# Image and text transformer with attention, routed experts and quantised feed-forward

A Trainium2 kernel in raw Bass, and a series of changes to it. Each change is traced through the code, then its result is given.

The kernel embeds 32 samples of 114 tokens into `H`, then `attention`, `experts` and `quant_ffn` update `H` in place and the last of them sends it to `out`. Work goes in 16 pairs of samples: `run_slots` emits slot 0, a hardware loop of seven trips with two slots each, and slot 15. TensorE fills PSUM banks, ScalarE applies Silu, Exp and copies, GPSIMD computes the norm roots and gates, and VectorE does the norms, products, rounding and residual adds. Ordering is by semaphores, and most of the counts in the slots come from `p.val(a, c)`, which is a times the pair number plus c. The Trainium skill (PSUM — Partial Sum Buffer) calls the ScalarE, VectorE and GpSimd queues strict FIFO and says that an engine-attached increment fires on completion, so a count raised by a later vector operation covers the earlier ones.

## The inputs

The reference program's inputs, by name, type and shape:

~~~text
x: float32 [32, 3, 96, 96]
x_txt: int32 [32, 77]
L0_tok_W: float32 [256, 768]
L0_tok_b: float32 [256]
L0_tok_pos_embedding: float32 [1, 37, 256]
L0_tok_cls_token: float32 [1, 1, 256]
L0_txt_embeddings: float32 [50257, 256]
L0_attn_w_attn: float32 [768, 256]
L0_attn_b_attn: float32 [768]
L0_attn_w_proj: float32 [256, 256]
L0_attn_b_proj: float32 [256]
L0_ffn_hasher_w: float32 [32, 256]
L0_ffn_keys: float32 [64, 32]
L0_ffn_values_down: float32 [64, 256, 32]
L0_ffn_values_up: float32 [64, 32, 256]
L0_ffn_scale: float32 [1]
L1_attn_w_q: float32 [16, 64, 256]
L1_attn_w_k: float32 [16, 64, 256]
L1_attn_w_v: float32 [16, 64, 256]
L1_attn_w_o: float32 [1024, 256]
L1_ffn_clip_x: float32 [1]
L1_ffn_clip_down: float32 [1]
L1_ffn_w_gate: float32 [704, 256]
L1_ffn_w_up: float32 [704, 256]
L1_ffn_w_down: float32 [256, 704]
~~~

## The kernel

This version passes the check below. Parts that the changes do not touch are left out, as marked.

~~~python
from contextlib import ExitStack
import concourse.bass as bass
from concourse import mybir
ALU = mybir.AluOpType
ACT = mybir.ActivationFunctionType
AX = mybir.AxisListType
F32 = mybir.dt.float32
BF16 = mybir.dt.bfloat16
I32 = mybir.dt.int32
U32 = mybir.dt.uint32
P = 128
B = 32
S = 114
NIMG = 37
NTXT = 77
D = 256
KC = D // P
PAIR = 2 * S
NPAIR = B // 2
HEADS = 16
UNITS = 8
QCOLS = 4 * S
MASKED = -1.0e30
EPS = 1.0e-5
TOK_K = 768 // P
TOK_G = 3
EXPERTS = 64
EDIM = 32
ETILES = EXPERTS * EDIM // P
TOPK = 4
INNER = 704
ITILES = (INNER + P - 1) // P
IROWS = [min(P, INNER - P * m) for m in range(ITILES)]
QMAX = 127.0
ROUND = 12582912.0
E_CONST = 2.718281828459045
class Pair:
    def __init__(self, p0, i=None):
        self.p0, self.i = p0, i
        self.first = i is None and p0 == 0
        self.last = i is None and p0 == NPAIR - 1
    def val(self, a, c):
        n = a * self.p0 + c
        return n if self.i is None else self.i * (2 * a) + n
    def shift(self, n):
        return Pair(self.p0 + n, self.i)
def run_slots(eng, slot):
    slot(Pair(0))
    with eng.Fori(0, (NPAIR - 2) // 2) as i:
        slot(Pair(1, i))
        slot(Pair(2, i))
    slot(Pair(NPAIR - 1))
def rows_of(H, p, s):
    b = p.val(2, s)
    if isinstance(b, int):
        return H[0:S, b, :]
    return H[0:S, bass.ds(b, 1), :].rearrange("p a d -> p (a d)")
class Banks:
    def __init__(self, front, first, middle, last):
        self.front, self.first, self.middle, self.last = front, first, middle, last
    def uses(self, p):
        return self.front if p is None else self.first if p.first else self.last if p.last else self.middle
    def at(self, p, use):
# ... lines 64 to 73 left out
        return whole % 2, whole // 2 if p.i is None else p.i * a + whole // 2
    def step(self, p, t):
        return [u for at, u in self.uses(p) if at == t]
def consts_on_chip(nc, sb, sem):
# ... lines 78 to 109 left out
def after_constants(eng, c):
    eng.wait_ge(c["made"], 1)
class Norm:
# ... lines 113 to 120 left out
    def moments(self, dve, q):
        for s in range(2):
            dve.bn_stats(self.stats[0:S, s, :], rows_of(self.H, q, s)).then_inc(self.stats_done, 1)
    def wait_moments(self, dve, q):
        dve.wait_ge(self.stats_done, q.val(2, 2))
    def aggregate(self, dve, q):
        for s in range(2):
            dve.bn_aggr(self.mv[0:S, s, :], self.stats[0:S, s, :]).then_inc(self.mv_done, 1)
    def root(self, pool, q):
        pool.wait_ge(self.mv_done, q.val(2, 2))
        pool.tensor_tensor(self.vareps[0:S, :], self.mv[0:S, :, 1], self.c["eps"][0:S, :], ALU.add).then_inc(self.vareps_done, 1)
        pool.wait_ge(self.vareps_done, q.val(1, 1))
        pool.tensor_tensor(self.rstd[0:S, :], self.vareps[0:S, :], self.c["neghalf"][0:S, :],
                           ALU.pow).then_inc(self.rstd_done, 1)
    def rows(self, dve, q, dst, ready):
        dve.wait_ge(self.rstd_done, q.val(1, 1))
        for s in range(2):
            dve.tensor_scalar(dst(s), rows_of(self.H, q, s), self.mv[0:S, s, 0:1], self.rstd[0:S, s:s + 1],
                              ALU.subtract, ALU.mult).then_inc(ready, 1)
def attention(nc, name, H, c, w, HD, sb, psum, sem):
    ident, identb, mask, ones = c["ident"], c["identb"], c["mask"], c["ones"]
    ROW = 32 if HD == 16 else 64
    HPT = P // ROW
    QT = HEADS // HPT
    VN = HEADS * HD
    KO = VN // P
    VW = HD + 1
    bias = HD == 16
    SCALE = float(HD) ** -0.5
# ... lines 150 to 154 left out
    E = [sb(name + f"E{k}", [P, 4, S], F32) for k in range(4)]
# ... lines 156 to 169 left out
    VH = [(s, h) for s in range(2) for h in range(max(1, VN // 512))] if VN > D else [(None, 0)]
    OC = [(a, min(a + 4, KO)) for a in range(0, KO, 4)]
# ... lines 172 to 179 left out
    END = Pair(NPAIR)
# ... lines 181 to 200 left out
    with block:
# ... lines 202 to 230 left out
            def weigh(p, u):
                k, s, r = u % 2, u // 4, u % 4
                if u == 0:
                    for x in VH[-2:]:
                        wait_copied(pe, before(p), ("v", *x))
                pe.wait_ge(pT_done, p.val(8, u + 1))
                if not (p.first and u < 2):
                    pe.wait_ge(on_done, p.val(8, u - 1))
                for i in range(4):
                    tile, row = head_place(i, r)
                    m = pe.matmul(psO[k][0:S, i * VW:(i + 1) * VW], pT[k][0:S, i, :],
                                  v[p.p0 % 2][s][0:S, HPT * tile + row // ROW, :], start=True, stop=True)
                m.then_inc(pv_done, 1)
# ... lines 244 to 313 left out
        def _(act):
# ... lines 315 to 350 left out
            def exps(p, u):
                act.wait_ge(sub_done, p.val(8, u + 1))
                e = E[u % 4][0:S].rearrange("p a k -> p (a k)")
                act.activation(e, e, ACT.Exp, scale=SCALE).then_inc(exp_done, 1)
            for q in w["loaded"]:
                act.wait_ge(q, 16)
            for _, use in banks.front:
                copy_out(None, use, Pair(0))
            def slot(p):
                for t in range(UNITS):
                    exps(p, t)
                    for use in banks.step(p, t):
                        copy_out(p, use, whose(p, use))
                    if t >= 2:
                        pT_copy(p, t - 2)
                    elif not p.first:
                        pT_copy(p.shift(-1), t + 6)
# ... lines 368 to 374 left out
        def _(pool):
            norm.root(pool, Pair(0))
            def slot(p):
                if not p.last:
                    norm.root(pool, p.shift(1))
            run_slots(pool, slot)
        @block.vector
        def _(dve):
            def rows(p, q):
                if p is not None:
                    k, n = bank_of(before(p), ("xT",))
                    dve.wait_ge(filled[k], n + 1)
                norm.rows(dve, q, lambda s: xn[0:S, s, :], xn_done)
# ... lines 388 to 406 left out
            def residual(p, use, q):
                k, n = bank_of(p, use)
                dve.wait_ge(filled[k], n + 1)
                h = rows_of(H, q, use[1])
                dve.tensor_tensor(h, psM[k][0:S, 0:D], h, ALU.add).then_inc(copied[k], 1)
            for k in range(2):
                for s in range(2):
                    dve.memset(v[k][s][0:S, :, HD:VW], 1.0).then_inc(ones_done, 1)
            norm.moments(dve, Pair(0))
            norm.wait_moments(dve, Pair(0))
            norm.aggregate(dve, Pair(0))
            rows(None, Pair(0))
            def slot(p):
                for t in range(UNITS):
                    if t == 2 and not p.last:
                        rows(p, p.shift(1))
                    if t == 1 and not p.last:
                        norm.wait_moments(dve, p.shift(1))
                    scores(p, t)
                    if t == 0 and not p.last:
                        norm.moments(dve, p.shift(1))
                    if t == 1 and not p.last:
                        norm.aggregate(dve, p.shift(1))
                    for use in banks.step(p, t):
                        if use[0] == "proj":
                            residual(p, use, whose(p, use))
                    if t >= 3:
                        normalise(p, t - 3)
                    elif not p.first:
                        normalise(p.shift(-1), t + 5)
            run_slots(dve, slot)
            last = Pair(NPAIR - 1)
            for t in range(3):
                normalise(last, t + 5)
            for _, use in after:
                if use[0] == "proj":
                    residual(END, use, last)
def experts(nc, name, H, c, w, sb, psum, sem):
    ident, identb, sel = c["ident"], c["identb"], c["sel"]
    norm = Norm(name, c, H, sb, sem)
    xn = [sb(name + f"xn{k}", [P, 2, D], F32) for k in range(2)]
    xT = [sb(name + f"xT{k}", [P, KC, 2, S], F32) for k in range(2)]
    hT = sb(name + "hT", [EDIM, 2, S], F32)
    sim = sb(name + "sim", [P, 2, EXPERTS], F32)
    top = sb(name + "top", [P, 2, 8], F32)
    at = sb(name + "at", [P, 2, 8], U32)
    atf = sb(name + "atf", [P, 2, 8], F32)
    diff = sb(name + "diff", [P, 2, TOPK], F32)
    ew = sb(name + "ew", [P, 2, TOPK], F32)
    esum = sb(name + "esum", [P, 2, 1], F32)
    erecip = sb(name + "erecip", [P, 2, 1], F32)
    gate = sb(name + "gate", [P, 2, TOPK], F32)
    hit = sb(name + "hit", [P, 2, EXPERTS, TOPK], F32)
    wrow = sb(name + "wrow", [P, 2, EXPERTS], F32)
    wparts = sb(name + "wparts", [P, 2, 2, EXPERTS], BF16)
    wT = [sb(name + f"wT{k}", [P, 2, S], BF16) for k in range(2)]
    act_s = [sb(name + f"silu{k}", [P, 2, S], F32) for k in range(2)]
    hid = [sb(name + f"hid{k}", [P, 2, S], F32) for k in range(4)]
    step = [sb(name + f"step{s}", [P, D], F32) for s in range(2)]
    psD = [psum(name + f"psD{k}", [P, 512], F32) for k in range(2)]
    psW = [psum(name + f"psW{k}", [P, 512], F32) for k in range(2)]
    psU = [psum(name + f"psU{k}", [P, 512], F32) for k in range(2)]
    psM = [psum(name + f"psM{k}", [P, 512], F32) for k in range(2)]
    xn_done, down_done, spread_done, silu_done, hid_done, up_done, h_step, h_done = (sem(name + n) for n in (
        "xn_done", "down_done", "spread_done", "silu_done", "hid_done", "up_done", "h_step", "h_done"))
    top_done, at_done, pool_step, gate_done, gates_read, w_step, wparts_done = (sem(name + n) for n in (
        "top_done", "at_done", "pool_step", "gate_done", "gates_read", "w_step", "wparts_done"))
    filled = [sem(name + f"filled{k}") for k in range(2)]
    copied = [sem(name + f"copied{k}") for k in range(2)]
    front = [(3, ("xT",)), (5, ("hash",)), (7, ("sim",)), (14, ("wT",))]
    banks = Banks(front, front, front, [])
    NT = ETILES
    def before(p):
        return None if p.first else p.shift(-1)
# ... lines 481 to 484 left out
    with block:
        @block.tensor
        def _(pe):
            def shared(p, use, q):
                k, n = banks.at(p, use)
                bank = psM[k]
                if not isinstance(n, int) or n > 0:
                    pe.wait_ge(copied[k], n)
                if use[0] == "xT":
                    pe.wait_ge(xn_done, q.val(2, 2))
                    for kc in range(KC):
                        for s in range(2):
                            m = pe.transpose(bank[:, (2 * kc + s) * S:(2 * kc + s + 1) * S],
                                             xn[q.p0 % 2][0:S, s, kc * P:(kc + 1) * P], ident[0:S, 0:S])
                elif use[0] == "hash":
                    wait_copied(pe, p, ("xT",))
                    for kc in range(KC):
                        m = pe.matmul(bank[0:EDIM, 0:PAIR], w["hash"][:, kc, :],
                                      xT[q.p0 % 2][:, kc].rearrange("p s k -> p (s k)"), start=(kc == 0), stop=(kc == KC - 1))
                elif use[0] == "sim":
                    wait_copied(pe, p, ("hash",))
# ... lines 506 to 530 left out
            def up(p, j):
                if j == 0 and not p.first:
                    pe.wait_ge(h_step, p.val(2, 0))
                pe.wait_ge(hid_done, p.val(NT, j + 1))
                for s in range(2):
# ... lines 536 to 542 left out
            def slot(p):
                for t in range(NT):
                    down(p, t)
                    for use in banks.step(p, t):
                        shared(p, use, p.shift(1))
                    if t >= 2:
                        up(p, t - 2)
                    elif not p.first:
                        up(p.shift(-1), t + NT - 2)
# ... lines 552 to 555 left out
        def _(act):
            def copy_out(p, use, q):
                if use[0] == "sim":
                    return
                k, n = banks.at(p, use)
                act.wait_ge(filled[k], n + 1)
                if use[0] == "xT":
                    m = act.activation(xT[q.p0 % 2][:].rearrange("p c s k -> p (c s k)"), psM[k][:, 0:2 * PAIR], ACT.Copy)
                elif use[0] == "hash":
                    m = act.activation(hT[:].rearrange("p s k -> p (s k)"), psM[k][0:EDIM, 0:PAIR], ACT.Copy)
                else:
                    m = act.activation(wT[q.p0 % 2][:].rearrange("p s k -> p (s k)"),
                                       psM[k][:, :].bitcast(BF16)[:, 0:PAIR], ACT.Copy)
                m.then_inc(copied[k], 1)
            def silu(p, j):
                act.wait_ge(down_done, p.val(NT, j + 1))
                if not (p.first and j < 2):
                    act.wait_ge(hid_done, p.val(NT, j - 1))
                act.activation(act_s[j % 2][:].rearrange("p s k -> p (s k)"), psD[j % 2][:, 0:PAIR],
                               ACT.Silu).then_inc(silu_done, 1)
            for _, use in banks.front:
                copy_out(None, use, Pair(0))
            def slot(p):
                for t in range(NT):
                    silu(p, t)
                    for use in banks.step(p, t):
                        copy_out(p, use, p.shift(1))
            run_slots(act, slot)
        @block.gpsimd
        def _(pool):
            def gates(q):
                pool.wait_ge(top_done, q.val(2, 2))
                if not q.first:
                    pool.wait_ge(gates_read, q.val(4, 0))
                pool.tensor_tensor(diff[0:S], top[0:S, :, 0:TOPK], top[0:S, :, 0:1].to_broadcast([S, 2, TOPK]),
                                   ALU.subtract).then_inc(pool_step, 1)
                pool.wait_ge(pool_step, q.val(5, 1))
                pool.tensor_tensor(ew[0:S], c["e"][0:S, :].rearrange("p (s k) -> p s k", s=2), diff[0:S],
                                   ALU.pow).then_inc(pool_step, 1)
                pool.wait_ge(pool_step, q.val(5, 2))
                pool.tensor_tensor(diff[0:S, :, 0:2], ew[0:S, :, 0:2], ew[0:S, :, 2:4], ALU.add).then_inc(pool_step, 1)
                pool.wait_ge(pool_step, q.val(5, 3))
                pool.tensor_tensor(esum[0:S], diff[0:S, :, 0:1], diff[0:S, :, 1:2], ALU.add).then_inc(pool_step, 1)
                pool.wait_ge(pool_step, q.val(5, 4))
                pool.tensor_tensor(erecip[0:S], esum[0:S], c["minus1"][0:S, :].unsqueeze(2), ALU.pow).then_inc(pool_step, 1)
                pool.wait_ge(at_done, q.val(2, 2))
                pool.wait_ge(pool_step, q.val(5, 5))
                pool.tensor_tensor(gate[0:S], ew[0:S], erecip[0:S].to_broadcast([S, 2, TOPK]), ALU.mult).then_inc(gate_done, 1)
                pool.tensor_copy(atf[0:S], at[0:S]).then_inc(gate_done, 1)
            norm.root(pool, Pair(0))
            gates(Pair(0))
            def slot(p):
                if not p.last:
                    norm.root(pool, p.shift(1))
                    gates(p.shift(1))
            run_slots(pool, slot)
        @block.vector
        def _(dve):
            def rows(p, q):
                norm.rows(dve, q, lambda s: xn[q.p0 % 2][0:S, s, :], xn_done)
            def find_top(p, q):
                k, n = banks.at(p, ("sim",))
# ... lines 618 to 627 left out
            def spread_gates(q):
# ... lines 629 to 638 left out
                dve.wait_ge(gates_read, q.val(4, 4))
                dve.tensor_reduce(wrow[0:S], hit[0:S], AX.X, ALU.add).then_inc(w_step, 1)
                dve.wait_ge(w_step, q.val(2, 1))
                dve.tensor_copy(wparts[0:S, :, 0, :], wrow[0:S]).then_inc(w_step, 1)
                dve.wait_ge(w_step, q.val(2, 2))
                for s in range(2):
                    dve.tensor_tensor(wparts[0:S, s, 1, :], wrow[0:S, s, :], wparts[0:S, s, 0, :],
                                      ALU.subtract).then_inc(wparts_done, 1)
            def weigh(p, j):
                k = j % 2
                dve.wait_ge(spread_done, p.val(NT, j + 1))
                dve.wait_ge(silu_done, p.val(NT, j + 1))
                if not (p.first and j < 4):
                    dve.wait_ge(up_done, p.val(NT, j - 3))
                dve.tensor_tensor(hid[j % 4][:].rearrange("p s k -> p (s k)"), act_s[k][:].rearrange("p s k -> p (s k)"),
                                  psW[k][:, 0:PAIR], ALU.mult).then_inc(hid_done, 1)
            def residual(p):
                dve.wait_ge(up_done, p.val(NT, NT))
                for s in range(2):
                    dve.scalar_tensor_tensor(step[s][0:S, :], psU[s][0:S, 0:D], w["scale"][0:S, 0:1], xn[p.p0 % 2][0:S, s, :],
                                             ALU.mult, ALU.add).then_inc(h_step, 1)
                dve.wait_ge(h_step, p.val(2, 2))
                for s in range(2):
                    h = rows_of(H, p, s)
                    dve.tensor_tensor(h, h, step[s][0:S, :], ALU.add).then_inc(h_done, 1)
            for q in w["loaded"]:
                dve.wait_ge(q, 16)
            norm.moments(dve, Pair(0))
            norm.wait_moments(dve, Pair(0))
            norm.aggregate(dve, Pair(0))
            rows(None, Pair(0))
            find_top(None, Pair(0))
            spread_gates(Pair(0))
            def slot(p):
                for t in range(NT):
                    if t == 1 and not p.last:
                        norm.wait_moments(dve, p.shift(1))
                    if t == 2 and not p.first:
                        dve.wait_ge(h_done, p.val(2, 0))
                    weigh(p, t)
                    if t == 1 and not p.first:
                        residual(p.shift(-1))
                    if not p.last:
                        if t == 0:
                            norm.moments(dve, p.shift(1))
                        if t == 1:
                            norm.aggregate(dve, p.shift(1))
                        if t == 2:
                            rows(p, p.shift(1))
                        if t == 7:
                            find_top(p, p.shift(1))
                        if t == 12:
                            spread_gates(p.shift(1))
            run_slots(dve, slot)
            residual(Pair(NPAIR - 1))
def quant_ffn(nc, name, H, c, w, out, sb, psum, sem):
    ident, identb = c["ident"], c["identb"]
    block_sems = {}
    norm = Norm(name, c, H, sb, sem)
    xs = sb(name + "xs", [P, B, D], F32)
    wrange = sb(name + "wrange", [P, 2 * ITILES + KC], F32)
# ... lines 700 to 718 left out
    aq = [sb(name + f"aq{k}", [P, ITILES, S], BF16) for k in range(2)]
    step = [xr[:, k, :] for k in range(2)]
    bank = [psum(name + f"ps{k}", [P, 512], F32) for k in range(8)]
    chain = sem(name + "weights_step")
    w_filled, w_copied = sem(name + "w_filled"), sem(name + "w_copied")
    xs_done, xabs_done = sem(name + "xs_done"), sem(name + "xabs_done")
    gmax_done, sig_step, sig_done = sem(name + "gmax_done"), sem(name + "sig_step"), sem(name + "sig_done")
    diag_done, spread_done = sem(name + "diag_done"), sem(name + "spread_done")
    xr_done, xq_done, xT_filled, xT_copied = (sem(name + n) for n in ("xr_done", "xq_done", "xT_filled", "xT_copied"))
    gu_done, sg_done, a_done, aabs_done = (sem(name + n) for n in ("gu_done", "sg_done", "a_done", "aabs_done"))
    ar_done, aq_step, aq_done, down_done, step_done, h_done, out_done = (sem(name + n) for n in (
        "ar_done", "aq_step", "aq_done", "down_done", "step_done", "h_done", "out_done"))
    NROWT = 2 * ITILES + KC
    tiles = [(w["gate"][0:IROWS[m], m, :], IROWS[m], D) for m in range(ITILES)]
# ... lines 733 to 737 left out
    with nc.Block() as block:
        @block.gpsimd
        def _(pool):
            norm.root(pool, Pair(0))
            def slot(p):
                if not p.last:
                    norm.root(pool, p.shift(1))
            run_slots(pool, slot)
            for k in range(2):
                pool.tensor_scalar(sig[:, k, 0:1], w["clip"][:, k:k + 1], -1.0, None, ALU.mult).then_inc(sig_step, 1)
            pool.wait_ge(sig_step, 2)
            pool.tensor_tensor(sig[:, :, 1:2], c["e"][:, 0:2].unsqueeze(2), sig[:, :, 0:1], ALU.pow).then_inc(sig_step, 1)
            pool.wait_ge(sig_step, 3)
            pool.tensor_scalar(sig[:, :, 2:3], sig[:, :, 1:2], 1.0, None, ALU.add).then_inc(sig_done, 1)
        @block.vector
        def _(dve):
            for q in w["loaded"]:
                dve.wait_ge(q, 16)
            n = 0
            dve.memset(wrange[:], 1.0).then_inc(chain, 1)
            n += 1
            dve.wait_ge(chain, n)
            for k, (src, r, width) in enumerate(tiles):
                dve.tensor_reduce(wrange[0:r, k:k + 1], src, AX.X, ALU.max, apply_absolute_value=True).then_inc(chain, 1)
                n += 1
            dve.wait_ge(chain, n)
            dve.tensor_scalar(wscale[:], wrange[:], 1.0 / QMAX, None, ALU.mult).then_inc(chain, 1)
            n += 1
            dve.wait_ge(chain, n)
            dve.reciprocal(wrecip[:], wscale[:]).then_inc(chain, 1)
            n += 1
            dve.wait_ge(chain, n)
            for k, (src, r, width) in enumerate(tiles):
                dve.wait_ge(chain, n)
                dve.tensor_scalar(rounded[0:r, 0:width], src, wrecip[0:r, k:k + 1], ROUND, ALU.mult, ALU.add).then_inc(chain, 1)
                n += 1
                dve.wait_ge(chain, n)
                if k >= 2:
                    dve.wait_ge(w_filled, k - 1)
                dve.tensor_scalar(gq[k % 2][0:r, 0:width], rounded[0:r, 0:width], ROUND, None,
                                  ALU.subtract).then_inc(chain, 1)
                n += 1
            norm.moments(dve, Pair(0))
            norm.wait_moments(dve, Pair(0))
            norm.aggregate(dve, Pair(0))
            def slot(p):
                norm.rows(dve, p, lambda s: rows_of(xs, p, s), xs_done)
                if not p.last:
                    norm.moments(dve, p.shift(1))
                    norm.wait_moments(dve, p.shift(1))
                dve.wait_ge(xs_done, p.val(2, 2))
                b = p.val(2, 0)
                both = xs[0:S, bass.ds(b, 2), :] if not isinstance(b, int) else xs[0:S, b:b + 2, :]
                col = p.val(1, 0)
                dst = xabs[0:S, bass.ds(col, 1)] if not isinstance(col, int) else xabs[0:S, col:col + 1]
                dve.tensor_reduce(dst, both, AX.XY, ALU.max, apply_absolute_value=True).then_inc(xabs_done, 1)
                if not p.last:
                    norm.aggregate(dve, p.shift(1))
            run_slots(dve, slot)
        @block.tensor
        def _(pe):
            for k, (src, r, width) in enumerate(tiles):
                pe.wait_ge(chain, 1 + NROWT + 2 + 2 * (k + 1))
                if k >= 2:
                    pe.wait_ge(w_copied, k - 1)
                o = bank[k % 2][:, :].bitcast(BF16)
                for j in range((width + P - 1) // P):
                    cols = min(P, width - j * P)
                    m = pe.transpose(o[0:cols, j * P:j * P + r], gq[k % 2][0:r, j * P:j * P + cols], identb[0:r, 0:r])
                m.then_inc(w_filled, 1)
        @block.scalar
        def _(act):
            for k, (src, r, width) in enumerate(tiles):
                act.wait_ge(w_filled, k + 1)
                o = bank[k % 2][:, :].bitcast(BF16)
                if k < 2 * ITILES:
                    which, m = k // ITILES, k % ITILES
                    x = act.activation(guT[:, which, :, m * P:m * P + r],
                                       o[:, 0:KC * P].rearrange("p (c r) -> p c r", r=P)[:, :, 0:r], ACT.Copy)
                else:
                    half = k - 2 * ITILES
                    full = INNER // P
                    act.activation(dT[:, 0:full, half * P:(half + 1) * P],
                                   o[:, 0:full * P].rearrange("p (c r) -> p c r", r=P), ACT.Copy)
                    x = act.activation(dT[0:IROWS[-1], full, half * P:(half + 1) * P],
                                       o[0:IROWS[-1], full * P:(full + 1) * P], ACT.Copy)
                x.then_inc(w_copied, 1)
    step_sem = sem(name + "scale_step")
    gcol = sb(name + "gcol", [P, 2], F32)
    gtmp = sb(name + "gtmp", [P, 2], F32)
    sigma = sb(name + "sigma", [P, 2], F32)
    qs = sb(name + "qs", [P, 2], F32)
    qr = sb(name + "qr", [P, 2], F32)
    def global_scale(k, parts, npart):
        with nc.Block() as block:
            base = 6 * k
            @block.vector
            def _(dve):
                dve.memset(gcol[:, k:k + 1], 0.0).then_inc(step_sem, 1)
                dve.wait_ge(step_sem, base + 1)
                dve.tensor_reduce(gcol[0:npart, k:k + 1], parts, AX.XY, ALU.max).then_inc(step_sem, 1)
                dve.reciprocal(sigma[:, k:k + 1], sig[:, k, 2:3]).then_inc(step_sem, 1)
                dve.wait_ge(gmax_done, k + 1)
                dve.wait_ge(step_sem, base + 3)
                dve.tensor_scalar(qs[:, k:k + 1], gtmp[:, k:k + 1], sigma[:, k:k + 1], 1.0 / QMAX, ALU.mult,
                                  ALU.mult).then_inc(step_sem, 1)
                dve.wait_ge(step_sem, base + 4)
                dve.reciprocal(qr[:, k:k + 1], qs[:, k:k + 1]).then_inc(step_sem, 1)
                if k == 0:
                    dve.tensor_scalar(gsc[:], wscale[:, 0:2 * ITILES], qs[:, 0:1], None, ALU.mult).then_inc(step_sem, 1)
                else:
                    for h in range(KC):
                        dve.tensor_scalar(diag[:, h, :], ident[:], wscale[:, 2 * ITILES + h:2 * ITILES + h + 1],
                                          qs[:, 1:2], ALU.mult, ALU.mult).then_inc(diag_done, 1)
                    dve.wait_ge(spread_done, 1)
                    dve.tensor_copy(downscale[:], bank[0][:, 0:D]).then_inc(step_sem, 1)
            @block.gpsimd
            def _(pool):
                pool.wait_ge(step_sem, base + 2)
                pool.partition_all_reduce(gtmp[:, k:k + 1], gcol[:, k:k + 1], P,
                                          bass.bass_isa.ReduceOp.max).then_inc(gmax_done, 1)
            @block.tensor
            def _(pe):
                if k == 1:
                    pe.wait_ge(diag_done, KC)
                    pe.matmul(bank[0][:, 0:D], c["ones"][:, :], diag[:].rearrange("p h k -> p (h k)"), start=True,
                              stop=True).then_inc(spread_done, 1)
    global_scale(0, xabs[0:S, :].unsqueeze(1), S)
    with nc.Block() as block:
        M = ITILES
        @block.vector
        def _(dve):
            def quantize(q):
                b = q.val(2, 0)
                x = xs[0:S, bass.ds(b, 2), :] if not isinstance(b, int) else xs[0:S, b:b + 2, :]
                dve.tensor_scalar(x, x, qr[0:S, 0:1], QMAX, ALU.mult, ALU.min).then_inc(xr_done, 1)
                dve.wait_ge(xr_done, q.val(2, 1))
                if not q.first:
                    dve.wait_ge(xq_done, q.val(1, 0))
                dve.tensor_scalar(xr[0:S], x, -QMAX - 1.0, ROUND, ALU.max, ALU.add).then_inc(xr_done, 1)
                if not (q.first or q.p0 == 1 and q.i is None):
                    dve.wait_ge(xT_filled, q.val(1, -1))
                dve.wait_ge(xr_done, q.val(2, 2))
                dve.tensor_scalar(xq[q.p0 % 2][0:S], xr[0:S], ROUND, None, ALU.subtract).then_inc(xq_done, 1)
            def product(p, m):
                r, k = IROWS[m], m % 2
                dve.wait_ge(sg_done, p.val(M, m + 1))
                dve.scalar_tensor_tensor(a[0:r, m, columns(p)], bank[3 + (p.p0 * M + m) % 4][0:r, PAIR:2 * PAIR],
                                         gsc[0:r, ITILES + m:ITILES + m + 1], sg[k][0:r].rearrange("p s k -> p (s k)"),
                                         ALU.mult, ALU.mult).then_inc(a_done, 1)
            def absmax(p):
                dve.wait_ge(a_done, p.val(M, M))
                full = INNER // P
                n = p.val(1, 0)
                cell = bass.ds(n, 1) if not isinstance(n, int) else slice(n, n + 1)
                dve.tensor_reduce(aabs[:, 0, cell], a[:, 0:full, columns(p)], AX.XY, ALU.max,
                                  apply_absolute_value=True).then_inc(aabs_done, 1)
                r = IROWS[-1]
                dve.tensor_reduce(aabs[0:r, 1, cell], a[0:r, full, columns(p)], AX.X, ALU.max,
                                  apply_absolute_value=True).then_inc(aabs_done, 1)
            dve.memset(aabs[:], 0.0).then_inc(aabs_done, 1)
            dve.wait_ge(aabs_done, 1)
            quantize(Pair(0))
            def slot(p):
                for m in range(M):
                    product(p, m)
                    if m == 1 and not p.last:
                        quantize(p.shift(1))
                    if m == 2 and not p.first:
                        absmax(p.shift(-1))
            run_slots(dve, slot)
            absmax(Pair(NPAIR - 1))
        @block.tensor
        def _(pe):
            def turn(q):
                k = q.p0 % 2
                pe.wait_ge(xq_done, q.val(1, 1))
                if not (q.first or q.p0 == 1 and q.i is None):
                    pe.wait_ge(xT_copied, q.val(1, -1))
                o = bank[k][:, :].bitcast(BF16)
                for kc in range(KC):
                    for s in range(2):
                        m = pe.transpose(o[:, (2 * kc + s) * S:(2 * kc + s + 1) * S], xq[k][0:S, s, kc * P:(kc + 1) * P],
                                         identb[0:S, 0:S])
                m.then_inc(xT_filled, 1)
            def gate_up(p, m):
                r = IROWS[m]
                if m == 0:
                    pe.wait_ge(xT_copied, p.val(1, 1))
                if not (p.first and m < 4):
                    pe.wait_ge(a_done, p.val(M, m - 3))
                for which in range(2):
                    for kc in range(KC):
                        x = pe.matmul(bank[3 + (p.p0 * M + m) % 4][0:r, which * PAIR:(which + 1) * PAIR],
                                      guT[:, which, kc, m * P:m * P + r],
                                      xqT[p.p0 % 2][:, kc].rearrange("p s k -> p (s k)"), start=(kc == 0), stop=(kc == KC - 1))
                x.then_inc(gu_done, 1)
            turn(Pair(0))
            def slot(p):
                for m in range(M):
                    gate_up(p, m)
                    if m == 3 and not p.last:
                        turn(p.shift(1))
            run_slots(pe, slot)
        @block.scalar
        def _(act):
            def copy_out(q):
                k = q.p0 % 2
                act.wait_ge(xT_filled, q.val(1, 1))
                act.activation(xqT[k][:].rearrange("p c s k -> p (c s k)"), bank[k][:, :].bitcast(BF16)[:, 0:2 * PAIR],
                               ACT.Copy).then_inc(xT_copied, 1)
            def silu(p, m):
                r, k = IROWS[m], m % 2
                act.wait_ge(gu_done, p.val(M, m + 1))
                if not (p.first and m < 2):
                    act.wait_ge(a_done, p.val(M, m - 1))
                act.activation(sg[k][0:r].rearrange("p s k -> p (s k)"), bank[3 + (p.p0 * M + m) % 4][0:r, 0:PAIR],
                               ACT.Silu, scale=gsc[0:r, m:m + 1]).then_inc(sg_done, 1)
            copy_out(Pair(0))
            def slot(p):
                for m in range(M):
                    silu(p, m)
                    if m == 4 and not p.last:
                        copy_out(p.shift(1))
            run_slots(act, slot)
    global_scale(1, aabs[:], P)
    with nc.Block() as block:
        def sample_cols(p, s):
            n = p.val(PAIR, s * S)
            return bass.ds(n, S) if not isinstance(n, int) else slice(n, n + S)
        parts = [(P, slice(0, INNER // P)), (IROWS[-1], slice(INNER // P, ITILES))]
        @block.vector
        def _(dve):
            def quantize(p, s):
                for n, (r, t) in enumerate(parts):
                    dve.tensor_scalar(ar[s][0:r, t], a[0:r, t, sample_cols(p, s)], qr[0:r, 1:2], QMAX, ALU.mult,
                                      ALU.min).then_inc(ar_done, 1)
                dve.wait_ge(ar_done, p.val(4, 2 * s + 2))
                for n, (r, t) in enumerate(parts):
                    dve.tensor_scalar(ar[s][0:r, t], ar[s][0:r, t], -QMAX - 1.0, ROUND, ALU.max, ALU.add).then_inc(aq_step, 1)
            def residual(p, s):
                dve.wait_ge(down_done, p.val(2, s + 1))
                dve.tensor_tensor(step[s][0:S, :], bank[s][0:S, 0:D], downscale[0:S, :], ALU.mult).then_inc(step_done, 1)
                dve.wait_ge(step_done, p.val(2, s + 1))
                h = rows_of(H, p, s)
                dve.tensor_tensor(h, h, step[s][0:S, :], ALU.add).then_inc(h_done, 1)
            def slot(p):
                for s in range(2):
                    if not p.first:
                        dve.wait_ge(aq_done, p.val(4, 2 * s - 2))
                        dve.wait_ge(h_done, p.val(2, s - 1))
                    quantize(p, s)
                    if s == 1:
                        residual(p, 0)
                    elif not p.first:
                        residual(p.shift(-1), 1)
            run_slots(dve, slot)
            residual(Pair(NPAIR - 1), 1)
        @block.scalar
        def _(act):
            def slot(p):
                for s in range(2):
                    act.wait_ge(aq_step, p.val(4, 2 * s + 2))
                    if not p.first:
                        act.wait_ge(down_done, p.val(2, s - 1))
                    for r, t in parts:
                        act.activation(aq[s][0:r, t], ar[s][0:r, t], ACT.Copy, bias=-ROUND).then_inc(aq_done, 1)
            run_slots(act, slot)
        @block.tensor
        def _(pe):
            def slot(p):
                for s in range(2):
                    pe.wait_ge(aq_done, p.val(4, 2 * s + 2))
                    if not p.first:
                        pe.wait_ge(step_done, p.val(2, s - 1))
                    for m in range(ITILES):
                        r = IROWS[m]
                        x = pe.matmul(bank[s][0:S, 0:D], aq[s][0:r, m, :], dT[0:r, m, :], start=(m == 0),
                                      stop=(m == ITILES - 1))
                    x.then_inc(down_done, 1)
            run_slots(pe, slot)
        @block.sync
        def _(sp):
            def slot(p):
                for s in range(2):
                    sp.wait_ge(h_done, p.val(2, s + 1))
                    b = p.val(2, s)
                    dst = out[bass.ds(b, 1), :, :].rearrange("a s d -> (a s) d") if not isinstance(b, int) else out[b, :, :]
                    sp.dma_start(dst, rows_of(H, p, s)).then_inc(out_done, 16)
            run_slots(sp, slot)
            sp.wait_ge(out_done, 16 * B)
def program(nc, t, out):
    with ExitStack() as whole:
# ... lines 1031 to 1036 left out
        H = sb("H", [P, B, D], F32)
# ... lines 1038 to 1075 left out
def embed(nc, t, H, c, made, loads, sb, psum, sem):
    tiles = [(g, min(TOK_G, B - g)) for g in range(0, B, TOK_G)]
    patches = sb("patches", [P, TOK_K, B, NIMG], F32)
    W = sb("tok_W", [P, TOK_K, D], F32)
# ... lines 1080 to 1087 left out
    with nc.Block() as block:
        @block.sync
        def _(sp):
            sp.dma_start(idx[:], t["idx"]).then_inc(idx_in, 16)
            sp.dma_start(W[:], t["tok_W"]).then_inc(W_in, 16)
            for k in range(TOK_K):
                sp.dma_start(patches[:, k].rearrange("p b n -> p (b n)"), t["patches"][:, k, :]).then_inc(patches_in[k], 16)
            sp.dma_start(pos[:], t["tok_pos"]).then_inc(pos_in, 16)
            sp.dma_start(add[:], t["tok_add"]).then_inc(pos_in, 16)
            for s, src, q in reversed(loads):
                sp.dma_start(s[:], src).then_inc(q, 16)
        @block.gpsimd
        def _(pool):
            pool.wait_ge(idx_in, 16)
            for b in range(B):
                pool.indirect_dma_start(H[NIMG:S, b, :], None, t["emb"],
                                        bass.IndirectOffsetOnAxis(ap=idx[:, b:b + 1].bitcast(U32), axis=0)).then_inc(words_in, 16)
            build_consts(pool, c, made)
            pool.wait_ge(words_in, 16 * B)
        @block.tensor
        def _(pe):
            pe.wait_ge(W_in, 16)
            for q in patches_in:
                pe.wait_ge(q, 16)
            for n, (b, g) in enumerate(tiles):
                if n >= 2:
                    pe.wait_ge(rows_done, n - 1)
                for k in range(TOK_K):
                    m = pe.matmul(ps[n % 2][0:g * NIMG, 0:D], patches[:, k, b:b + g, :].rearrange("p b n -> p (b n)"),
                                  W[:, k, :], start=(k == 0), stop=(k == TOK_K - 1))
                m.then_inc(proj_done, 1)
        @block.vector
        def _(dve):
            dve.wait_ge(pos_in, 32)
            dve.tensor_tensor(pos[:], pos[:], add[:], ALU.add).then_inc(pos_done, 1)
            dve.wait_ge(pos_done, 1)
            for n, (b, g) in enumerate(tiles):
                r = g * NIMG
                dve.wait_ge(proj_done, n + 1)
                dve.tensor_tensor(rows[0:r, n, :], ps[n % 2][0:r, 0:D], pos[0:r, :], ALU.add).then_inc(rows_done, 1)
        @block.scalar
        def _(act):
            for n, (b, g) in enumerate(tiles):
                act.wait_ge(rows_done, n + 1)
                for k in range(g):
                    act.dma_start(H[0:NIMG, b + k, :], rows[k * NIMG:(k + 1) * NIMG, n, :]).then_inc(images_in, 16)
            act.wait_ge(images_in, 16 * B)
def kernel(x, x_txt, L0_tok_W, L0_tok_b, L0_tok_pos_embedding, L0_tok_cls_token, L0_txt_embeddings, L0_attn_w_attn,
# ... lines 1136 to 1144 left out
    def on_partitions(v):
        return np.tile(np.asarray(v).reshape(1, -1), (P, 1))
    G, PX, C = 6, 16, 3
# ... lines 1148 to 1150 left out
    tok_add = np.concatenate([np.asarray(L0_tok_cls_token)[0], np.tile(np.asarray(L0_tok_b)[None], (NIMG - 1, 1))])
# ... lines 1152 to 1162 left out
    arrays = {
# ... lines 1164 to 1167 left out
        "tok_pos": np.tile(np.asarray(L0_tok_pos_embedding)[0], (TOK_G, 1)),
        "tok_add": np.tile(tok_add, (TOK_G, 1)),
# ... lines 1170 to 1190 left out
    t = {n[:-5]: nc.dram_tensor(n, a.shape, mybir.dt.from_np(a.dtype), kind="ExternalInput").ap() for n, a in arrays.items()}
    out = nc.dram_tensor("out_dram", (B, S, D), F32, kind="ExternalOutput").ap()
# ... lines 1193 to 1196 left out
~~~

## The check

Each version is built for the chip and then run in the instruction-level simulator with its race detector on. The run must end, and the outputs must be finite and agree with the reference within bounds. A version can fail by a data race (a PSUM bank conflict among them), a semaphore race, a deadlock, NaN or inf, wrong values, a read of memory that it has not written, or a refusal by the build. The simulator fills memory that was never written with NaN and refuses most reads of bytes that still belong to an earlier tile.

## Change 1, to the kernel above

~~~diff
--- before.py
+++ after.py
@@ -654,6 +654,8 @@
                                   psW[k][:, 0:PAIR], ALU.mult).then_inc(hid_done, 1)
             def residual(p):
                 dve.wait_ge(up_done, p.val(NT, NT))
+                if not p.first:
+                    dve.wait_ge(h_done, p.val(2, 0))
                 for s in range(2):
                     dve.scalar_tensor_tensor(step[s][0:S, :], psU[s][0:S, 0:D], w["scale"][0:S, 0:1], xn[p.p0 % 2][0:S, s, :],
                                              ALU.mult, ALU.add).then_inc(h_step, 1)
@@ -673,8 +675,6 @@
                 for t in range(NT):
                     if t == 1 and not p.last:
                         norm.wait_moments(dve, p.shift(1))
-                    if t == 2 and not p.first:
-                        dve.wait_ge(h_done, p.val(2, 0))
                     weigh(p, t)
                     if t == 1 and not p.first:
                         residual(p.shift(-1))
@@ -768,7 +768,6 @@
             n += 1
             dve.wait_ge(chain, n)
             for k, (src, r, width) in enumerate(tiles):
-                dve.wait_ge(chain, n)
                 dve.tensor_scalar(rounded[0:r, 0:width], src, wrecip[0:r, k:k + 1], ROUND, ALU.mult, ALU.add).then_inc(chain, 1)
                 n += 1
                 dve.wait_ge(chain, n)
@@ -872,8 +871,6 @@
                 x = xs[0:S, bass.ds(b, 2), :] if not isinstance(b, int) else xs[0:S, b:b + 2, :]
                 dve.tensor_scalar(x, x, qr[0:S, 0:1], QMAX, ALU.mult, ALU.min).then_inc(xr_done, 1)
                 dve.wait_ge(xr_done, q.val(2, 1))
-                if not q.first:
-                    dve.wait_ge(xq_done, q.val(1, 0))
                 dve.tensor_scalar(xr[0:S], x, -QMAX - 1.0, ROUND, ALU.max, ALU.add).then_inc(xr_done, 1)
                 if not (q.first or q.p0 == 1 and q.i is None):
                     dve.wait_ge(xT_filled, q.val(1, -1))
@@ -977,6 +974,8 @@
                     dve.tensor_scalar(ar[s][0:r, t], ar[s][0:r, t], -QMAX - 1.0, ROUND, ALU.max, ALU.add).then_inc(aq_step, 1)
             def residual(p, s):
                 dve.wait_ge(down_done, p.val(2, s + 1))
+                if not p.first:
+                    dve.wait_ge(h_done, p.val(2, s - 1))
                 dve.tensor_tensor(step[s][0:S, :], bank[s][0:S, 0:D], downscale[0:S, :], ALU.mult).then_inc(step_done, 1)
                 dve.wait_ge(step_done, p.val(2, s + 1))
                 h = rows_of(H, p, s)
@@ -985,7 +984,6 @@
                 for s in range(2):
                     if not p.first:
                         dve.wait_ge(aq_done, p.val(4, 2 * s - 2))
-                        dve.wait_ge(h_done, p.val(2, s - 1))
                     quantize(p, s)
                     if s == 1:
                         residual(p, 0)
~~~

In `experts` and the last block of `quant_ffn` the `h_done` wait moves into `residual`, and the per-tile `chain` wait and the `xq_done` wait in `quantize` are removed. Two things are to be checked: whether each tile's read of `rounded` is over before the next tile's write to it, and whether the read of `xr` into `xq` is over before the next pair's `quantize` rewrites `xr`.

`chain` stands at 17 when the rounding loop opens: one memset, `NROWT` = 14 reductions, then `wscale` and `wrecip`. Tile 0 writes `rounded` (18), waits for 18, and its second `tensor_scalar` reads `rounded` into `gq[0]` (19). Tile 1 opens with a write to the same `rounded`. The newest count awaited is still 18, the write of tile 0; `dve.wait_ge(w_filled, k - 1)` begins at tile 2 and stands after the write. So tile 1's write is not ordered after tile 0's read. The Trainium skill (VectorE: DVE Perf Modes) draws an operation consuming its last input before the next issues, though it adds that a next operation that is not held starts earlier; whatever a chip would do, the race detector's rule is broken.

For `xr`, `quantize(q)` reads it last in the operation that raises `xq_done`. The next `quantize` scales `x` and waits for `xr_done` at 2q + 3, raised by that scaling, which stands behind the read in the FIFO queue. That read is over in time. The `h_done` waits ask only for adds already issued. The race on `rounded` remains.

Verdict: it fails with a data race.

Result: the version failed with a data race.

~~~text
RaceCondition: Single-core race (core 0)
WRITE(f1_rounded) without proper synchronization with prior op READ(f1_rounded) which is DVE instruction #1943, but this WRITE is only synchronized with DVE instructions through #1942.
Prior Instruction I-5702 : DVE TensorScalarPtr wait:S[f1_weights_step]>=18 out=[dt.bfloat16@f1_gq0_set:[[704, 128], [1, 256]]] in=[dt.float32@f1_rounded_set:[[704, 128], [1, 256]], 12582912] op0=AluOpType.subtract reverse0=False op1=AluOpType.bypass reverse1=False apply_transpose=False is_tensor_scalar_addr=False is_scalar_tensor_tensor=False is_tensor_tensor_scan=False negate_second_output=False  update:S[f1_weights_step]++1
[cut]
~~~

## Change 2, to the kernel above

~~~diff
--- before.py
+++ after.py
@@ -654,6 +654,8 @@
                                   psW[k][:, 0:PAIR], ALU.mult).then_inc(hid_done, 1)
             def residual(p):
                 dve.wait_ge(up_done, p.val(NT, NT))
+                if not p.first:
+                    dve.wait_ge(h_done, p.val(2, 0))
                 for s in range(2):
                     dve.scalar_tensor_tensor(step[s][0:S, :], psU[s][0:S, 0:D], w["scale"][0:S, 0:1], xn[p.p0 % 2][0:S, s, :],
                                              ALU.mult, ALU.add).then_inc(h_step, 1)
@@ -673,8 +675,6 @@
                 for t in range(NT):
                     if t == 1 and not p.last:
                         norm.wait_moments(dve, p.shift(1))
-                    if t == 2 and not p.first:
-                        dve.wait_ge(h_done, p.val(2, 0))
                     weigh(p, t)
                     if t == 1 and not p.first:
                         residual(p.shift(-1))
@@ -985,7 +985,6 @@
                 for s in range(2):
                     if not p.first:
                         dve.wait_ge(aq_done, p.val(4, 2 * s - 2))
-                        dve.wait_ge(h_done, p.val(2, s - 1))
                     quantize(p, s)
                     if s == 1:
                         residual(p, 0)
~~~

The change moves the `h_done` wait of `experts` from step 2 of `slot` to the start of `residual`, and removes the one in the last `slot` of `quant_ffn`. Two things are to be checked: whether in `experts` the adds reading `step` finish before the next pair's `residual` rewrites it, and whether in `quant_ffn` the add reading `step[s]` finishes before `step[s]` is next written.

In `experts` the adds raise `h_done` twice per pair, so pairs 0 to n-1 bring it to 2n. `residual` for pair n now waits for `p.val(2, 0)` = 2n ahead of both `scalar_tensor_tensor` writes. Those adds were issued earlier on the same queue, so the count is reached, and it means that every earlier read of `step` is complete. For pair 0 the wait asks for 0.

In `quant_ffn`, slot n issues `quantize(p, 0)`, the residual of pair n-1 sample 1, `quantize(p, 1)`, then the residual of pair n sample 0. The add on `step[0]` for pair n-1 precedes `quantize(p, 0)`, which brings `aq_step` to 4n + 2. ScalarE waits for that and brings `aq_done` to 4n + 2; TensorE waits for that and raises `down_done` to 2n + 1; the next write to `step[0]` waits for 2n + 1. For `step[1]` the add precedes `quantize(p, 1)`, and the counts are 4n + 4, 4n + 4 and 2n + 2. The vector queue is FIFO, so each add is over before its buffer is rewritten.

Verdict: it passes the check.

Result: the version passed the check.

## Change 3, on top of change 2

~~~diff
--- before.py
+++ after.py
@@ -654,8 +654,6 @@
                                   psW[k][:, 0:PAIR], ALU.mult).then_inc(hid_done, 1)
             def residual(p):
                 dve.wait_ge(up_done, p.val(NT, NT))
-                if not p.first:
-                    dve.wait_ge(h_done, p.val(2, 0))
                 for s in range(2):
                     dve.scalar_tensor_tensor(step[s][0:S, :], psU[s][0:S, 0:D], w["scale"][0:S, 0:1], xn[p.p0 % 2][0:S, s, :],
                                              ALU.mult, ALU.add).then_inc(h_step, 1)
@@ -872,8 +870,6 @@
                 x = xs[0:S, bass.ds(b, 2), :] if not isinstance(b, int) else xs[0:S, b:b + 2, :]
                 dve.tensor_scalar(x, x, qr[0:S, 0:1], QMAX, ALU.mult, ALU.min).then_inc(xr_done, 1)
                 dve.wait_ge(xr_done, q.val(2, 1))
-                if not q.first:
-                    dve.wait_ge(xq_done, q.val(1, 0))
                 dve.tensor_scalar(xr[0:S], x, -QMAX - 1.0, ROUND, ALU.max, ALU.add).then_inc(xr_done, 1)
                 if not (q.first or q.p0 == 1 and q.i is None):
                     dve.wait_ge(xT_filled, q.val(1, -1))
@@ -977,6 +973,8 @@
                     dve.tensor_scalar(ar[s][0:r, t], ar[s][0:r, t], -QMAX - 1.0, ROUND, ALU.max, ALU.add).then_inc(aq_step, 1)
             def residual(p, s):
                 dve.wait_ge(down_done, p.val(2, s + 1))
+                if not p.first:
+                    dve.wait_ge(h_done, p.val(2, s - 1))
                 dve.tensor_tensor(step[s][0:S, :], bank[s][0:S, 0:D], downscale[0:S, :], ALU.mult).then_inc(step_done, 1)
                 dve.wait_ge(step_done, p.val(2, s + 1))
                 h = rows_of(H, p, s)
~~~

The change removes the `h_done` wait from `residual` in `experts` and the `xq_done` wait from `quantize`, and adds an `h_done` wait to `residual` in `quant_ffn`. Two things are to be checked: whether the adds reading `step` in `experts` finish before the next pair's writes to it, and whether the last read of `xr` finishes before `quantize` writes it again.

In slot n of `experts` the adds of pair n-1 are issued at step 1. `weigh` at step 2 stands behind them on the vector queue and raises `hid_done` to 16n + 3. `silu` at step 4 waits for `p.val(NT, j - 1)` = 16n + 3, and `weigh` at step 4 waits for `silu_done` at 16n + 5. The vector engine passes step 4 only when those adds are complete, the queue being FIFO. `step` is written next at step 1 of slot n + 1, or after `run_slots` for the last pair, and both come later.

`quantize(q)` reads `xr` last in the subtraction that raises `xq_done`. The next call issues the in-place scaling of `x` behind it and waits for `xr_done` at 2q + 3, which that scaling raises. The subtraction is therefore complete before `xr` is written again.

The added wait in `quant_ffn` asks for 2n + s - 1. The residuals run in sample order, so 2n + s adds are already issued ahead of it, and the count is reached.

Verdict: it passes the check.

Result: the version passed the check.

## Change 4, on top of change 3

~~~diff
--- before.py
+++ after.py
@@ -766,7 +766,6 @@
             n += 1
             dve.wait_ge(chain, n)
             for k, (src, r, width) in enumerate(tiles):
-                dve.wait_ge(chain, n)
                 dve.tensor_scalar(rounded[0:r, 0:width], src, wrecip[0:r, k:k + 1], ROUND, ALU.mult, ALU.add).then_inc(chain, 1)
                 n += 1
                 dve.wait_ge(chain, n)
@@ -983,6 +982,7 @@
                 for s in range(2):
                     if not p.first:
                         dve.wait_ge(aq_done, p.val(4, 2 * s - 2))
+                        dve.wait_ge(h_done, p.val(2, s - 1))
                     quantize(p, s)
                     if s == 1:
                         residual(p, 0)
~~~

The change removes the `chain` wait at the head of each tile in the weight-rounding loop and adds an `h_done` wait to the last `slot` of `quant_ffn`. Two things are to be checked: whether each tile's read of `rounded` is over before the next tile overwrites it, and whether the adds issued before each new `h_done` wait suffice to reach its count.

One memset, 14 reductions, `wscale` and `wrecip` bring `chain` to 17 before the rounding loop, and the wait ahead of the loop covers tile 0. Tile 0 writes `rounded` and raises 18; the engine waits for 18; the subtraction reads `rounded` and raises 19. Tile 1 then begins with its own write to `rounded`, while the highest count awaited is 18. `w_filled` is first awaited in tile 2, and only after that tile's write. The read of tile 0 is thus not known to be complete when tile 1 overwrites its input. Whatever a chip would do, the detector's rule is broken.

In the last `slot`, `p.val(2, s - 1)` is 2n - 1 for sample 0 and 2n for sample 1. Ahead of sample 0 the adds through pair n-1 sample 0 are issued, 2n - 1 of them; the residual of pair n-1 sample 1 then makes 2n before the second wait. Both counts are reached exactly, so neither wait can hang. The unordered write to `rounded` is a data race.

Verdict: it fails with a data race.

Result: the version failed with a data race.

~~~text
RaceCondition: Single-core race (core 0)
WRITE(f1_rounded) without proper synchronization with prior op READ(f1_rounded) which is DVE instruction #1943, but this WRITE is only synchronized with DVE instructions through #1942.
Prior Instruction I-5698 : DVE TensorScalarPtr wait:S[f1_weights_step]>=18 out=[dt.bfloat16@f1_gq0_set:[[704, 128], [1, 256]]] in=[dt.float32@f1_rounded_set:[[704, 128], [1, 256]], 12582912] op0=AluOpType.subtract reverse0=False op1=AluOpType.bypass reverse1=False apply_transpose=False is_tensor_scalar_addr=False is_scalar_tensor_tensor=False is_tensor_tensor_scan=False negate_second_output=False  update:S[f1_weights_step]++1
[cut]
~~~

## Change 5, to the kernel above

~~~diff
--- before.py
+++ after.py
@@ -673,8 +673,6 @@
                 for t in range(NT):
                     if t == 1 and not p.last:
                         norm.wait_moments(dve, p.shift(1))
-                    if t == 2 and not p.first:
-                        dve.wait_ge(h_done, p.val(2, 0))
                     weigh(p, t)
                     if t == 1 and not p.first:
                         residual(p.shift(-1))
~~~

The change removes the `h_done` wait that the vector engine makes at step 2 of each `slot` in `experts`. Two things are to be checked: whether the adds that read `step[s]` are complete before the next pair's `residual` writes `step[s]`, and whether `residual` has finished reading its `xn` buffer before `rows` refills that buffer at step 2.

`residual` for pair n-1 runs at step 1 of slot n and issues two adds that read `step[0]` and `step[1]`. At step 2 `weigh` follows them on the vector queue and raises `hid_done` to 16n + 3. ScalarE's `silu` at step 4 waits for `p.val(NT, j - 1)`, which is 16n + 3, and then raises `silu_done` to 16n + 5; `weigh` at step 4 waits for 16n + 5. Since the vector queue is strict FIFO, that count means the two adds are complete. `step` is written next at step 1 of slot n + 1, or after `run_slots` for pair 15. Both lie behind step 4 of slot n, so the reads are over.

The `xn` buffer of pair n-1 has index (n-1) % 2, and `rows` at step 2 fills index (n+1) % 2, the same one. `residual` reads it in its two `scalar_tensor_tensor` operations, which bring `h_step` to 2n. Before the adds it executes `dve.wait_ge(h_step, p.val(2, 2))`, which is 2n for pair n-1. Both reads are complete before step 2 begins.

Verdict: it passes the check.

Result: the version passed the check.

## Change 6, on top of change 2

~~~diff
--- before.py
+++ after.py
@@ -675,6 +675,8 @@
                 for t in range(NT):
                     if t == 1 and not p.last:
                         norm.wait_moments(dve, p.shift(1))
+                    if t == 2 and not p.first:
+                        dve.wait_ge(h_done, p.val(2, 0))
                     weigh(p, t)
                     if t == 1 and not p.first:
                         residual(p.shift(-1))
@@ -977,6 +979,8 @@
                     dve.tensor_scalar(ar[s][0:r, t], ar[s][0:r, t], -QMAX - 1.0, ROUND, ALU.max, ALU.add).then_inc(aq_step, 1)
             def residual(p, s):
                 dve.wait_ge(down_done, p.val(2, s + 1))
+                if not p.first:
+                    dve.wait_ge(h_done, p.val(2, s - 1))
                 dve.tensor_tensor(step[s][0:S, :], bank[s][0:S, 0:D], downscale[0:S, :], ALU.mult).then_inc(step_done, 1)
                 dve.wait_ge(step_done, p.val(2, s + 1))
                 h = rows_of(H, p, s)
~~~

The change adds an `h_done` wait at step 2 of `slot` in `experts`, beside the one in `residual`, and another at the start of `residual` in `quant_ffn`. Two things are to be checked: whether every `h_done` count waited for is reached by adds issued before that wait, and whether in `quant_ffn` the earlier read of `step[s]` is complete before `residual` rewrites it.

Slot n of `experts` calls `residual` for pair n-1 at step 1, and each call issues two adds that raise `h_done`. By step 2 a total of 2n adds is issued, and the new wait there asks for `p.val(2, 0)` = 2n. The wait inside `residual` for pair n-1 asks for 2n - 2, which the adds of earlier pairs supply. In `quant_ffn` the residuals run in sample order, so 2n + s adds are issued ahead of the residual of pair n sample s, and its wait asks for 2n + s - 1. The wait directly ahead of the adds is on `h_step` or `step_done`, raised by operations ahead of them on the same queue. Every count is reached.

In `quant_ffn`, the add that last read `step[s]` belongs to pair n-1 and is number 2(n-1) + s + 1 = 2n + s - 1. The new wait asks for exactly that count and stands before the `tensor_tensor` that writes `step[s]`. Pair 0 skips the wait or asks for 0, and no earlier residual used its buffers. The read is complete before each rewrite.

Verdict: it passes the check.

Result: the version passed the check.
